# A change to a kernel

A Trainium2 kernel in raw Bass. Each change is traced through the code before it is run; then its result is given, and at the end why.

## The inputs

From the reference program:

~~~python
kernel_name = 'mk_seq_preln_d1_jaxref_r4_ad0c8f'
~~~

The reference program's inputs, by name, type and shape:

~~~text
L0_attn_x: float32 [4, 1024, 512]
L0_attn_W_xproj: float32 [96, 512]
L0_attn_W_dt: float32 [512, 64]
L0_attn_b_dt: float32 [512]
L0_attn_A_log: float32 [512, 16]
L0_attn_D_param: float32 [512]
L0_ffn_w_fc: float32 [2048, 512]
L0_ffn_w_proj: float32 [512, 2048]
~~~

## The kernel

This version passes the check below. Parts that the changes do not touch are left out, as marked.

~~~python
from contextlib import ExitStack
import concourse.bass as bass
from concourse import mybir
ALU = mybir.AluOpType
ACT = mybir.ActivationFunctionType
AX = mybir.AxisListType
F32 = mybir.dt.float32
F16 = mybir.dt.float16
P = 128
LN_EPS = 1e-5
BIT_EPS = 1e-6
QB = 128.0
def build(nc, x, wx_t, wdt_t, b_dt, a_log, d_param, w_pieces, out):
    B, L, D = x.shape
    NS = a_log.shape[2]
    R = wdt_t.shape[0]
    WP, _, F = w_pieces.shape
    ND = D // P
    CH = 512
    NT = CH // P
    HALVES = L // CH
    STEPS = NS * ND
    FC = F // P
    NB = F // 512
    TILES = B * L // P
    XRING = 4
# ... lines 27 to 37 stand in the diff
    x1c = x1_dram.rearrange("(c a p) d -> p c a d", p=P, a=NT)
    x1i = x1_dram.rearrange("(i p) d -> p i d", p=P)
    c_dram = nc.dram_tensor("c_dram", (B * HALVES, NS, CH), F32).ap()
    with ExitStack() as ctx:
        def sb(name, shape, dt=F32):
            return ctx.enter_context(nc.sbuf_tensor(name, shape, dt))
        def ps(name, shape, dt=F32):
            return ctx.enter_context(nc.psum_tensor(name, shape, dt))
        def sem(name):
# ... lines 47 to 53 stand in the diff
        dpar = sb("dpar", [P, ND])
        neg_a = sb("neg_a", [P, ND, NS])
        w = sb("w", [P, WP, F], F16)
        wsum = sb("wsum", [P, WP])
        gam = sb("gam", [P, 2])
        thr = sb("thr", [P, WP])
        nthr = sb("nthr", [P, WP])
        mhalf = sb("mhalf", [P, 4])
        ln_eps = sb("ln_eps", [P, 4])
        bit_eps = sb("bit_eps", [P, 1])
        inv_f = sb("inv_f", [P, 1])
        gsum = sb("gsum", [P, 2])
        spare = sb("spare", [P, 1])
        xa = sb("xa", [P, NT, D])
        xb = sb("xb", [P, NT, D])
        s1 = sb("s1", [P, NT * D])
        raw = sb("raw", [P, F])
        ut = sb("ut", [P, ND, CH])
# ... lines 72 to 78 stand in the diff
        hh = sb("hh", [P, 4, CH])
        pp = sb("pp", [P, 4, CH])
        hst = sb("hst", [P, STEPS])
        st6 = sb("st6", [P, NT, 6])
        mv = sb("mv", [P, NT, 2])
        rs = sb("rs", [P, NT])
        cb = sb("cb", [P, CG, NS // CG * CH])
        y = ps("y", [P, NT, 512])
        dbu = ps("dbu", [P, 2, 512])
        aux = ps("aux", [P, 2, 512])
        w_in = sem("w_in")
        xa_in = sem("xa_in")
        xb_in = sem("xb_in")
# ... lines 92 to 94 left out
        id_ready = sem("id_ready")
        prep = sem("prep")
# ... lines 97 to 102 left out
        bn_ready = sem("bn_ready")
        ve_ready = sem("ve_ready")
        rs_ready = sem("rs_ready")
        u_ready = sem("u_ready")
        aux_full = sem("aux_full")
# ... lines 108 to 114 stand in the diff
        du_ready = sem("du_ready")
        skip_done = sem("skip_done")
        bs_ready = sem("bs_ready")
        btr_done = sem("btr_done")
        exp_ready = sem("exp_ready")
        scan_done = sem("scan_done")
        prod_done = sem("prod_done")
        rtr_done = sem("rtr_done")
        x1_added = sem("x1_added")
        x1_out = sem("x1_out")
# ... lines 125 to 139 stand in the diff
                sp.dma_start(xa[:, :, :], xc[:, 0]).then_inc(xa_in, 16)
                sp.dma_start(wx[:, :, :], wx_t.rearrange("(a p) e -> p a e", p=P)).then_inc(w_in, 16)
                sp.dma_start(wdt[:, :], wdt_t).then_inc(w_in, 16)
                sp.dma_start(bdt[:, :], b_dt).then_inc(w_in, 16)
                sp.dma_start(dpar[:, :], d_param).then_inc(w_in, 16)
                sp.dma_start(neg_a[:, :, :], a_log).then_inc(w_in, 16)
                for k in range(WP):
                    if k >= CG:
                        sp.wait_ge(abs_done[0], k - CG + 1)
                    sp.dma_start(cb[:, k % CG, :], w_pieces[k]).then_inc(sum_in[k], 16)
                sp.dma_start(xb[:, :, :], xc[:, 0]).then_inc(xb_in, 16)
                sp.wait_ge(u_ready, 1)
                sp.dma_start(xa[:, :, :], xc[:, 1]).then_inc(xa_in, 16)
                def store_c(c):
                    sp.wait_ge(aux_free, c * AUXN + (AUX0 + 5))
                    sp.dma_start(c_dram[bass.ds(c, 1)].rearrange("o n t -> (o n) t"), dc[R:R + NS, :]).then_inc(c_stored, 16)
                    sp.wait_ge(c_stored, c * 16 + 16)
                def spread_c(c, g):
                    rows = c_dram[bass.ds(c, 1), g * (NS // CG):(g + 1) * (NS // CG), :]
                    sp.dma_start(cb[:, g, :], rows.rearrange("o n t -> (o n t)").partition_broadcast(P)).then_inc(cb_in[g], 16)
                store_c(0)
                sp.wait_ge(abs_done[1], WP - CG)
                for g in range(CG):
# ... lines 163 to 169 stand in the diff
                        if more:
                            sp.wait_ge(u_ready, c + 2)
                            sp.dma_start(xa[:, :, :], xc[:, bass.ds(c + 2, 1)]).then_inc(xa_in, 16)
                        if nxt:
                            store_c(c + 1)
                            for g in range(CG):
                                sp.wait_ge(prod_done, c * STEPS + (PROD0 + (g + 1) * STEPS // CG))
                                spread_c(c + 1, g)
                        sp.wait_ge(x1_added, c * NT + 2 * NT)
                        sp.dma_start(x1c[:, bass.ds(c, 1)], xb[:, :, :]).then_inc(x1_out, 16)
# ... lines 180 to 196 stand in the diff
                def rstd(c):
                    pool.wait_ge(mv_ready, c + 1)
                    nc.gpsimd.tensor_tensor(rs[:, :], mv[:, :, 1], ln_eps[:, :], ALU.add).then_inc(ve_ready, 1)
                    pool.wait_ge(ve_ready, c + 1)
                    nc.gpsimd.tensor_tensor(rs[:, :], rs[:, :], mhalf[:, :], ALU.pow).then_inc(rs_ready, 1)
                def du(c, h, a):
                    pool.wait_ge(dchain, c * 16 + (13 + a))
                    nc.gpsimd.tensor_tensor(s1[:, a * CH:(a + 1) * CH], delta[:, h, a], ut[:, a], ALU.mult).then_inc(du_ready, 1)
                rstd(0)
# ... lines 206 to 229 stand in the diff
                    act.wait_ge(sum_in[k], 16)
                    nc.scalar.activation(w[:, k], cb[:, k % CG, :], ACT.Abs, accum_out=wsum[:, k:k + 1]).then_inc(abs_done[1], 1)
                def evac_ut(c, a):
                    act.wait_ge(skip_done, c + 1)
                    act.wait_ge(aux_full, c * AUXN + (a + 1))
                    nc.scalar.activation(ut[:, a], aux[:, a % 2], ACT.Copy).then_inc(aux_free, 1)
                def evac_dc(c):
# ... lines 237 to 259 stand in the diff
                        i.then_inc(bs_ready, 1)
                def evac_dut(c, h, t):
                    act.wait_ge(aux_full, c * AUXN + (11 + t))
                    nc.scalar.activation(dut[:, h, t], aux[:, t % 2], ACT.Copy).then_inc(aux_free, 1)
                act.sem_inc(aux_free, AUX0)
                for a in range(ND):
                    evac_ut(0, a)
                evac_dc(0)
                evac_bt(0, 0)
                for a in range(ND):
# ... lines 270 to 328 stand in the diff
                    for t in range(NT):
# ... lines 330 to 346 stand in the diff
                    nc.tensor.matmul(aux[:, a % 2], wdt[:, a * P:(a + 1) * P], dc[0:R, :],
                                     start=True, stop=True).then_inc(aux_full, 1)
                def make_dut(c, t):
                    pe.wait_ge(du_ready, c * ND + ND)
                    pe.wait_ge(aux_free, c * AUXN + (11 + t))
                    for a in range(ND):
                        i = nc.tensor.transpose(aux[:, t % 2, a * P:(a + 1) * P],
                                                s1[:, a * CH + t * P:a * CH + (t + 1) * P], ident[:, :])
                    i.then_inc(aux_full, 1)
# ... lines 356 to 362 stand in the diff
                for t in range(NT):
                    make_dut(0, t)
# ... lines 365 to 419 stand in the diff
                    if t == 0:
                        dve.wait_ge(xa_in, c * 16 + 16)
                    i = nc.vector.bn_stats(st6[:, t], xa[:, t])
                    if t == NT - 1:
                        i.then_inc(bn_ready, 1)
                def aggregate(c):
                    dve.wait_ge(bn_ready, c + 1)
                    carry_wait(c)
                    for t in range(NT):
                        i = nc.vector.bn_aggr(mv[:, t], st6[:, t])
                    i.then_inc(mv_ready, 1)
                def normalise(c, t):
                    if t == 0:
                        dve.wait_ge(rs_ready, c + 1)
                        if not isinstance(c, int) or c > 0:
                            dve.wait_ge(aux_full, c * AUXN)
                    i = nc.vector.tensor_scalar(s1[:, t * D:(t + 1) * D], xa[:, t], mv[:, t, 0:1], rs[:, t:t + 1],
                                                ALU.subtract, ALU.mult)
# ... lines 438 to 459 stand in the diff
                        dve.wait_ge(raw_in, c * 16 + 16)
                    r = raw[:, q * CH:(q + 1) * CH]
                    o = w[:, bass.ds(c, 1), q * CH:(q + 1) * CH].rearrange("p o f -> p (o f)")
                    if not second:
                        nc.vector.tensor_scalar(o, r, nthr[:, bass.ds(c, 1)], None, ALU.is_lt).then_inc(below_done, 1)
                    else:
                        dve.wait_ge(below_done, c * NT + (q + 1))
                        nc.vector.scalar_tensor_tensor(o, r, thr[:, bass.ds(c, 1)], o, ALU.is_gt,
                                                       ALU.subtract).then_inc(tern_done, 1)
                for t in range(NT):
                    stats(0, t)
                aggregate(0)
                for t in range(NT):
                    normalise(0, t)
                for k in range(CG):
                    dve.wait_ge(sum_in[k], 16)
                    nc.vector.tensor_reduce(wsum[:, k:k + 1], cb[:, k], AX.X, ALU.add,
                                            apply_absolute_value=True).then_inc(abs_done[0], 1)
                for k in range(16):
                    softplus(0, 0, k)
# ... lines 480 to 487 stand in the diff
                dve.wait_ge(gam_ready, 1)
                nc.vector.tensor_scalar(gam[:, :], gsum[:, :], 1.0 / (D * F), None, ALU.mult).then_inc(gam_ready, 1)
                dve.wait_ge(gam_ready, 2)
                for k in range(WP):
                    i = nc.vector.tensor_scalar(thr[:, k:k + 1], gam[:, k // CG:k // CG + 1], BIT_EPS, 0.5, ALU.add, ALU.mult)
                i.then_inc(gam_ready, 1)
                dve.wait_ge(gam_ready, 3)
                nc.vector.tensor_scalar(nthr[:, :], thr[:, :], -1.0, None, ALU.mult).then_inc(gam_ready, 1)
                dve.wait_ge(gam_ready, 4)
# ... lines 497 to 544 stand in the diff
        lo = cf[:, 3 * F:4 * F].bitcast(F16).rearrange("p (r f) -> p r f", r=2)
        xt = xb
        xaf = xa[:, :, :].rearrange("p a d -> p (a d)")
        xq = xaf[:, 0:2 * D].rearrange("p (r d) -> p r d", r=2)
# ... lines 549 to 553 left out
        tiny = sb("tiny", [P, 4, 24])
        xst6 = sb("xst6", [P, 6])
        tb = dbu
        ob = aux
# ... lines 558 to 585 left out
        def missed(i):
            return max(0, i - (TILES - AHEAD)) if isinstance(i, int) else 0
        def t_of_x(i):
            return i if isinstance(i, int) and i < AHEAD else (i - AHEAD) * TPT + (AHEAD + HT)
# ... lines 590 to 595 left out
        with nc.Block() as block:
            def groups(eng, slot):
                with eng.Fori(0, TILES // G - 1) as g:
# ... lines 599 to 603 left out
            def _(sp):
                for i in range(XRING):
                    sp.dma_start(xt[:, i:i + 1], x1i[:, i:i + 1]).then_inc(xt_in[i], 16)
                def slot(i, j, left):
                    sp.wait_ge(res_done, i + (RES0 + 1))
                    sp.dma_start(oc[:, bass.ds(i, 1)], xt[:, j:j + 1]).then_inc(out_done, 16)
                    if not isinstance(i, int):
                        sp.wait_ge(out_done, i * 16 + 16)
                        sp.dma_start(xt[:, j:j + 1], x1i[:, bass.ds(i + XRING, 1)]).then_inc(xt_in[j], 16)
                groups(sp, slot)
                sp.wait_ge(out_done, 16 * TILES)
            @block.gpsimd
            def _(pool):
# ... lines 617 to 621 left out
                def scale_x(i, j, base, n):
# ... lines 623 to 625 left out
                    link(nc.gpsimd.tensor_tensor(r, var, ln_eps[:, 0:1], ALU.add), base)
                    link(nc.gpsimd.tensor_tensor(r, r, mhalf[:, 0:1], ALU.pow), base)
                    link(nc.gpsimd.tensor_tensor(q, r, r, ALU.mult), base)
                    link(nc.gpsimd.tensor_tensor(q, q, var, ALU.mult), base)
# ... lines 630 to 633 left out
                    nc.gpsimd.tensor_tensor(tiny[:, j, SX:SX + 1], r, gam[:, 0:1], ALU.mult).then_inc(sx_ready, 1)
                    return count[0]
                def scale_h(i, j, base, n):
# ... lines 637 to 644 left out
                    nc.gpsimd.tensor_tensor(tiny[:, j, SH:SH + 1], r, gam[:, 1:2], ALU.mult).then_inc(sh_ready, 1)
# ... lines 646 to 659 left out
            def _(act):
# ... lines 661 to 666 left out
                def centre(i, j):
# ... lines 668 to 672 left out
                    nc.scalar.activation(hb[:, j % 2], hb[:, j % 2], ACT.Identity, bias=t[:, HNEG:HNEG + 1]).then_inc(centred, 1)
# ... lines 674 to 677 left out
                def hi_x(i, j, bank):
                    act.wait_ge(t_full, t_of_x(i) + 1)
                    nc.scalar.activation(xhi[:, j % 2], tb[:, bank], ACT.Copy).then_inc(hi_done, 1)
                def hi_h(i, j, k):
                    act.wait_ge(t_full, t_of_h(i, k) + 1)
                    nc.scalar.activation(hi[:, j % 2, k * 512:(k + 1) * 512], tb[:, bank_of_h(i, j, k)],
                                         ACT.Copy).then_inc(hi_done, 1)
# ... lines 685 to 777 left out
            def _(dve):
# ... lines 779 to 785 left out
                def quantise_x(i, j, base, n, freed):
# ... lines 787 to 796 left out
                    nc.vector.tensor_scalar(t[:, XA:XA + 1], t[:, XMAX:XMAX + 1], 1.0 / QB, None,
                                            ALU.mult).then_inc(xmax_ready, 1)
                    dve.wait_ge(xmax_ready, i + 1)
                    link(nc.vector.reciprocal(t[:, XK:XK + 1], t[:, XA:XA + 1]), base)
                    nc.vector.tensor_scalar(q, q, t[:, XK:XK + 1], QB, ALU.mult, ALU.min).then_inc(xq_ready, 1)
                    return count[0]
                def quantise_h(i, j, base, n):
# ... lines 804 to 808 left out
                    nc.vector.tensor_scalar(t[:, HA:HA + 1], t[:, HMAX:HMAX + 1], 1.0 / QB, None,
                                            ALU.mult).then_inc(hmax_ready, 1)
# ... lines 811 to 813 left out
                    nc.vector.tensor_scalar(h, h, t[:, HK:HK + 1], QB, ALU.mult, ALU.min).then_inc(hq_ready, 1)
                    return count[0]
                def low_part(k, bank, hi_part, lo_part):
                    dve.wait_ge(hi_done, k + 1)
                    nc.vector.scalar_tensor_tensor(lo_part, tb[:, bank], -QB, hi_part, ALU.max, ALU.subtract).then_inc(lo_done, 1)
# ... lines 819 to 826 left out
                def slot(i, j, left):
# ... lines 828 to 838 left out
                    nc.vector.scalar_tensor_tensor(xt[:, j], ob[:, j % 2], tiny[:, j, SH:SH + 1], xt[:, j],
                                                   ALU.mult, ALU.add).then_inc(res_done, 1)
# ... lines 841 to 844 left out
def kernel(L0_attn_x, L0_attn_W_xproj, L0_attn_W_dt, L0_attn_b_dt, L0_attn_A_log, L0_attn_D_param,
# ... lines 846 to 849 left out
    wx = np.asarray(L0_attn_W_xproj)
# ... lines 851 to 872 left out
~~~

## The check

Each version is built for the chip and then run in the instruction-level simulator with its race detector on. The run must end, and the outputs must be finite and agree with the reference within bounds. A version can fail by a data race, a semaphore race, a deadlock, NaN or inf, wrong values, a read of memory that it has not written, or a refusal by the build. The simulator fills memory that was never written with NaN and refuses most reads of bytes that still belong to an earlier tile. The race detector takes semaphore waits and drains, with what follows from them, as order. Queue order serves between TensorE's matmuls and transposes, except in the row-tile case below; on another engine it does not order a compute instruction's write after an earlier compute instruction's read, whatever the distance. It also counts as data races, when nothing orders them, two engines on one PSUM bank and 32-partition quadrant, reads included; two matmuls from different row tiles of one tiling mode into one bank and quadrant; and two Pool instructions in which different Q7 cores both read or both write the same 16 partitions, the cores being counted from each operand's start partition. A wait on an engine's compute instruction covers its earlier compute instructions. Most reads of SBUF or PSUM bytes last written under another tensor's name are refused, padding included.

## Change 1, to the kernel above

~~~diff
--- before.py
+++ after.py
@@ -27,11 +27,12 @@
     BS = 3
     CG = 4
     BEHIND = 3
-    LAG = 6
-    DVE_U, DVE_SOFT, DVE_W = 7, 38, 12
-    POOL_RSTD, POOL_DU = 5, 46
-    PE_U, PE_DC, PE_B, PE_Z, PE_DU = [9, 11, 13, 15], 18, 20, [22, 24, 26, 28], [50, 52, 54, 56]
-    ACT_SOFT = 37
+    LAG = 5
+    DVE_ADD, DVE_STATS, DVE_U, DVE_W, DVE_E, DVE_LN, DVE_SKIP = 3, [0, 1, 2, 4], 8, 12, 34, 44, 53
+    SOFT_AT = [DVE_E + k for k in (0, 1, 2, 2, 3, 4, 4, 5, 6, 6, 7, 8)] + [DVE_LN + k for k in range(4)]
+    POOL_RSTD, POOL_DU = 6, 47
+    PE_SKIP, PE_U, PE_DC, PE_B, PE_Z, PE_DU = 3, [10, 12, 14, 16], [17, 19, 21, 23], 28, [29, 32, 34, 36], [51, 53, 55, 57]
+    ACT_LN = 45
     xc = x.rearrange("b l d -> (b l) d").rearrange("(c a p) d -> p c a d", p=P, a=NT)
     oc = out.rearrange("b l d -> (b l) d").rearrange("(i p) d -> p i d", p=P)
     x1_dram = nc.dram_tensor("x1_dram", (B * L, D), F32).ap()
@@ -47,7 +48,6 @@
             return ctx.enter_context(nc.semaphore(name))
         ident = sb("ident", [P, P])
         ones = sb("ones", [P, P])
-        diag_d = sb("diag_d", [P, ND, P])
         wx = sb("wx", [P, ND, R + 2 * NS])
         wdt = sb("wdt", [R, D])
         bdt = sb("bdt", [P, ND])
@@ -72,7 +72,7 @@
         delta = sb("delta", [P, 2, ND, CH])
         dut = sb("dut", [P, 2, NT, D])
         s2 = [dut[:, k].rearrange("p a d -> p (a d)") for k in range(2)]
-        dc = sb("dc", [R + NS, CH])
+        dc = sb("dc", [P, CH])
         bt = sb("bt", [P, 2, NT, NS])
         bs = sb("bs", [P, BS, NT, D])
         da = sb("da", [P, 4, CH])
@@ -108,7 +108,8 @@
         aux_free = sem("aux_free")
         c_stored = sem("c_stored")
         cb_in = [sem(f"cb_in{k}") for k in range(CG)]
-        absz_ready = sem("absz_ready")
+        z_ready = sem("z_ready")
+        ud_ready = sem("ud_ready")
         e_ready = sem("e_ready")
         l_ready = sem("l_ready")
         dchain = sem("dchain")
@@ -125,15 +126,21 @@
         state_saved = sem("state_saved")
         AUXN = 14
         BTR0, SCAN0, PROD0, RTR0, AUX0 = 8, 4, 4, 4, 2
-        def chunk(b, h):
-            return b * HALVES + h
+        assert HALVES == 2
+        LAST = B * HALVES - 1
+        def is_first(c):
+            return isinstance(c, int) and c == 0
+        def has_next(c):
+            return not (isinstance(c, int) and c == LAST)
         def carry_wait(value):
             if not isinstance(value, int):
                 nc.vector.tensor_copy(spare[:, :], ones[:, 0:1])
-        def batches(eng, batch):
+        def chunks(eng, chunk):
+            chunk(0, 0, 0)
             with eng.Fori(0, B - 1) as b:
-                batch(b, True)
-            batch(B - 1, False)
+                chunk(b * HALVES + 1, 1, b)
+                chunk(b * HALVES + 2, 0, b + 1)
+            chunk(LAST, 1, B - 1)
         with nc.Block() as block:
             @block.sync
             def _(sp):
@@ -163,7 +170,7 @@
                     spread_c(0, g)
                 def batch(b, more):
                     for h in range(HALVES):
-                        c = chunk(b, h)
+                        c = b * HALVES + h
                         nxt = h + 1 < HALVES or more
                         sp.wait_ge(tern_done, c * NT + NT)
                         sp.dma_start(raw[:, :], w_pieces[bass.ds(c, 1)].rearrange("o p f -> (o p) f")).then_inc(raw_in, 16)
@@ -180,17 +187,20 @@
                         if nxt:
                             sp.wait_ge(x1_out, c * 16 + 16)
                             sp.dma_start(xb[:, :, :], xc[:, bass.ds(c + 1, 1)]).then_inc(xb_in, 16)
-                batches(sp, batch)
+                with sp.Fori(0, B - 1) as b:
+                    batch(b, True)
+                batch(B - 1, False)
                 sp.wait_ge(x1_out, 16 * B * HALVES)
             @block.gpsimd
             def _(pool):
                 nc.gpsimd.memset(ident[:, :], 0.0).then_inc(id_ready, 1)
                 nc.gpsimd.memset(ones[:, :], 1.0).then_inc(id_ready, 1)
+                nc.gpsimd.memset(dc[:, :], 0.0).then_inc(id_ready, 1)
                 nc.gpsimd.memset(mhalf[:, :], -0.5).then_inc(const_ready, 1)
                 nc.gpsimd.memset(ln_eps[:, :], LN_EPS).then_inc(const_ready, 1)
                 nc.gpsimd.memset(bit_eps[:, :], BIT_EPS).then_inc(const_ready, 1)
                 nc.gpsimd.memset(inv_f[:, :], 1.0 / F).then_inc(const_ready, 1)
-                pool.wait_ge(id_ready, 2)
+                pool.wait_ge(id_ready, 3)
                 nc.gpsimd.affine_select(out=ident[:, :], in_=ident[:, :], compare_op=ALU.not_equal, fill=1.0,
                                         base=0, pattern=[[-1, P]], channel_multiplier=1).then_inc(id_ready, 1)
                 pool.wait_ge(const_ready, 4)
@@ -206,24 +216,22 @@
                 for a in range(ND):
                     du(0, 0, a)
                 pool.sem_inc(prod_done, PROD0)
-                def batch(b, more):
-                    for h in range(HALVES):
-                        c = chunk(b, h)
-                        nxt = h + 1 < HALVES or more
-                        for s in range(STEPS):
-                            if nxt and s == POOL_RSTD:
-                                rstd(c + 1)
-                            if nxt and POOL_DU <= s < POOL_DU + ND:
-                                du(c + 1, 1 - h, s - POOL_DU)
-                            n = s // ND
-                            per = NS // CG
-                            if s % (ND * per) == 0:
-                                pool.wait_ge(cb_in[n // per], c * 16 + 16)
-                            pool.wait_ge(scan_done, c * STEPS + (SCAN0 + s + 1))
-                            pool.wait_ge(rtr_done, c * STEPS + (s + 1))
-                            nc.gpsimd.tensor_tensor(pp[:, s % 4], hh[:, s % 4], cb[:, n // per, n % per * CH:(n % per + 1) * CH],
-                                                    ALU.mult).then_inc(prod_done, 1)
-                batches(pool, batch)
+                def chunk(c, h, b):
+                    nxt = has_next(c)
+                    for s in range(STEPS):
+                        if nxt and s == POOL_RSTD:
+                            rstd(c + 1)
+                        if nxt and POOL_DU <= s < POOL_DU + ND:
+                            du(c + 1, 1 - h, s - POOL_DU)
+                        n = s // ND
+                        per = NS // CG
+                        if s % (ND * per) == 0:
+                            pool.wait_ge(cb_in[n // per], c * 16 + 16)
+                        pool.wait_ge(scan_done, c * STEPS + (SCAN0 + s + 1))
+                        pool.wait_ge(rtr_done, c * STEPS + (s + 1))
+                        nc.gpsimd.tensor_tensor(pp[:, s % 4], hh[:, s % 4], cb[:, n // per, n % per * CH:(n % per + 1) * CH],
+                                                ALU.mult).then_inc(prod_done, 1)
+                chunks(pool, chunk)
             @block.scalar
             def _(act):
                 def magnitudes(k):
@@ -237,23 +245,23 @@
                     act.wait_ge(aux_full, c * AUXN + 5)
                     if not isinstance(c, int) or c > 0:
                         act.wait_ge(c_stored, c * 16)
-                    nc.scalar.activation(dc[:, :], aux[0:R + NS, 0], ACT.Copy).then_inc(aux_free, 1)
+                    nc.scalar.activation(dc[0:R + 2 * NS, :], aux[0:R + 2 * NS, 0], ACT.Copy).then_inc(aux_free, 1)
                 def evac_bt(c, h):
                     act.wait_ge(aux_full, c * AUXN + 6)
-                    nc.scalar.activation(bt[:, h], aux[:, 1, 0:NT * NS].rearrange("p (a n) -> p a n", a=NT),
+                    nc.scalar.activation(bt[:, h], aux[:, 1].rearrange("p (a n) -> p a n", a=NT)[:, :, R + NS:R + 2 * NS],
                                          ACT.Copy).then_inc(aux_free, 1)
                 def evac_z(c, h, a):
                     act.wait_ge(aux_full, c * AUXN + (7 + a))
+                    nc.scalar.activation(delta[:, h, a], aux[:, a % 2], ACT.Identity, bias=bdt[:, a:a + 1]).then_inc(z_ready, 1)
                     nc.scalar.activation(s2[h][:, a * CH:(a + 1) * CH], aux[:, a % 2], ACT.Abs,
-                                         bias=bdt[:, a:a + 1]).then_inc(absz_ready, 1)
-                    nc.scalar.activation(delta[:, h, a], aux[:, a % 2], ACT.Identity, bias=bdt[:, a:a + 1]).then_inc(aux_free, 1)
+                                         bias=bdt[:, a:a + 1]).then_inc(aux_free, 1)
                 def exp_z(c, h, a):
-                    act.wait_ge(absz_ready, c * ND + (a + 1))
+                    act.wait_ge(aux_free, c * AUXN + (AUX0 + 7 + a))
                     nc.scalar.activation(s1[:, a * CH:(a + 1) * CH], s2[h][:, a * CH:(a + 1) * CH], ACT.Exp,
                                          scale=-1.0).then_inc(e_ready, 1)
-                def log_z(c, h):
-                    act.wait_ge(e_ready, c * ND + ND)
-                    nc.scalar.activation(s2[h], s1[:, :], ACT.Ln, bias=1.0).then_inc(l_ready, 1)
+                def log_z(c):
+                    act.wait_ge(dchain, c * 16 + 11)
+                    nc.scalar.activation(s1[:, :], s1[:, :], ACT.Ln, bias=1.0).then_inc(l_ready, 1)
                 def scale_b(h, n, t):
                     i = nc.scalar.activation(bs[:, n % BS, t], dut[:, h, t], ACT.Copy, scale=bt[:, h, t, n:n + 1])
                     if t == NT - 1:
@@ -270,59 +278,57 @@
                     evac_z(0, 0, a)
                 for a in range(ND):
                     exp_z(0, 0, a)
-                log_z(0, 0)
+                log_z(0)
                 act.wait_ge(w_in, 5 * 16)
                 nc.scalar.activation(neg_a[:, :, :], neg_a[:, :, :], ACT.Exp).then_inc(prep, 1)
                 for k in range(CG, WP):
                     magnitudes(k)
                 for t in range(NT):
                     evac_dut(0, 0, t)
-                def batch(b, more):
-                    for h in range(HALVES):
-                        c = chunk(b, h)
-                        nxt = h + 1 < HALVES or more
-                        act.wait_ge(aux_free, c * AUXN + (AUX0 + AUXN))
-                        for s in range(STEPS):
-                            n, a = divmod(s, ND)
-                            if nxt:
-                                k = s - LAG
-                                if k in PE_U:
-                                    evac_ut(c + 1, PE_U.index(k))
-                                if k == PE_DC:
-                                    evac_dc(c + 1)
-                                if k == PE_B:
-                                    evac_bt(c + 1, 1 - h)
-                                if k in PE_Z:
-                                    evac_z(c + 1, 1 - h, PE_Z.index(k))
-                                if k - 1 in PE_Z:
-                                    exp_z(c + 1, 1 - h, PE_Z.index(k - 1))
-                                if s == ACT_SOFT:
-                                    log_z(c + 1, 1 - h)
-                                if k in PE_DU:
-                                    evac_dut(c + 1, 1 - h, PE_DU.index(k))
-                            if s == 0:
-                                act.wait_ge(btr_done, c * STEPS + BTR0)
-                                for t in range(NT):
-                                    scale_b(h, 0, t)
-                            act.wait_ge(scan_done, c * STEPS + (s + 1))
-                            nc.scalar.activation(da[:, s % 4], delta[:, h, a], ACT.Exp,
-                                                 scale=neg_a[:, a, n:n + 1]).then_inc(exp_ready, 1)
-                            if n + 1 < NS:
-                                if a == 0:
-                                    act.wait_ge(btr_done, c * STEPS + (s + BTR0 - 4))
-                                scale_b(h, n + 1, a)
+                def chunk(c, h, b):
+                    nxt = has_next(c)
+                    act.wait_ge(aux_free, c * AUXN + (AUX0 + AUXN))
+                    for s in range(STEPS):
+                        n, a = divmod(s, ND)
                         if nxt:
-                            for k in PE_DU:
-                                if k + LAG >= STEPS:
-                                    evac_dut(c + 1, 1 - h, PE_DU.index(k))
+                            k = s - LAG
+                            if k in PE_U:
+                                evac_ut(c + 1, PE_U.index(k))
+                            if k == PE_DC[-1]:
+                                evac_dc(c + 1)
+                            if k == PE_B:
+                                evac_bt(c + 1, 1 - h)
+                            if k in PE_Z:
+                                evac_z(c + 1, 1 - h, PE_Z.index(k))
+                            if k - 1 in PE_Z:
+                                exp_z(c + 1, 1 - h, PE_Z.index(k - 1))
+                            if s == ACT_LN:
+                                log_z(c + 1)
+                            if k in PE_DU:
+                                evac_dut(c + 1, 1 - h, PE_DU.index(k))
+                        if s == 0:
+                            act.wait_ge(btr_done, c * STEPS + BTR0)
+                            for t in range(NT):
+                                scale_b(h, 0, t)
+                        act.wait_ge(scan_done, c * STEPS + (s + 1))
+                        nc.scalar.activation(da[:, s % 4], delta[:, h, a], ACT.Exp,
+                                             scale=neg_a[:, a, n:n + 1]).then_inc(exp_ready, 1)
+                        if n + 1 < NS:
+                            if a == 0:
+                                act.wait_ge(btr_done, c * STEPS + (s + BTR0 - 4))
+                            scale_b(h, n + 1, a)
+                    if nxt:
+                        for k in PE_DU:
+                            if k + LAG >= STEPS:
+                                evac_dut(c + 1, 1 - h, PE_DU.index(k))
                 act.wait_ge(prep, 2)
-                batches(act, batch)
+                chunks(act, chunk)
             @block.tensor
             def _(pe):
                 pe.sem_inc(rtr_done, RTR0)
                 pe.sem_inc(btr_done, BTR0)
                 pe.sem_inc(skip_done, 1)
-                pe.wait_ge(id_ready, 3)
+                pe.wait_ge(id_ready, 4)
                 def make_ut(c, a):
                     pe.wait_ge(u_ready, c + 1)
                     pe.wait_ge(aux_free, c * AUXN + (a + 1))
@@ -330,17 +336,18 @@
                         i = nc.tensor.transpose(aux[:, a % 2, t * P:(t + 1) * P],
                                                 s1[:, t * D + a * P:t * D + (a + 1) * P], ident[:, :])
                     i.then_inc(aux_full, 1)
-                def make_dc(c):
-                    pe.wait_ge(aux_free, c * AUXN + (AUX0 + 4))
-                    for a in range(ND):
-                        i = nc.tensor.matmul(aux[0:R + NS, 0], wx[:, a, 0:R + NS], ut[:, a], start=(a == 0), stop=(a == ND - 1))
-                    i.then_inc(aux_full, 1)
+                def make_dc(c, a):
+                    if a == 0:
+                        pe.wait_ge(aux_free, c * AUXN + (AUX0 + 3))
+                    if a == ND - 1:
+                        pe.wait_ge(aux_free, c * AUXN + (AUX0 + 4))
+                    i = nc.tensor.matmul(aux[0:R + 2 * NS, 0], wx[:, a], ut[:, a], start=(a == 0), stop=(a == ND - 1))
+                    if a == ND - 1:
+                        i.then_inc(aux_full, 1)
                 def make_bt(c):
-                    pe.wait_ge(aux_free, c * AUXN + (AUX0 + 4))
+                    pe.wait_ge(aux_free, c * AUXN + (AUX0 + 5))
                     for t in range(NT):
-                        for a in range(ND):
-                            i = nc.tensor.matmul(aux[:, 1, t * NS:(t + 1) * NS], ut[:, a, t * P:(t + 1) * P],
-                                                 wx[:, a, R + NS:R + 2 * NS], start=(a == 0), stop=(a == ND - 1))
+                        i = nc.tensor.transpose(aux[:, 1, t * P:(t + 1) * P], dc[:, t * P:(t + 1) * P], ident[:, :])
                     i.then_inc(aux_full, 1)
                 def make_z(c, a):
                     pe.wait_ge(aux_free, c * AUXN + (7 + a))
@@ -356,7 +363,8 @@
                 for a in range(ND):
                     make_ut(0, a)
                 pe.wait_ge(w_in, 5 * 16)
-                make_dc(0)
+                for a in range(ND):
+                    make_dc(0, a)
                 make_bt(0)
                 for a in range(ND):
                     make_z(0, a)
@@ -365,55 +373,58 @@
                 pe.wait_ge(abs_done[0], CG)
                 pe.wait_ge(abs_done[1], WP - CG)
                 nc.tensor.matmul(y[:, 0, 0:WP], ones[:, :], wsum[:, :], start=True, stop=True).then_inc(gam_psum, 1)
-                pe.wait_ge(prep, 3)
+                pe.wait_ge(prep, 2)
                 pe.wait_ge(gam_ready, 1)
-                def batch(b, more):
-                    for h in range(HALVES):
-                        c = chunk(b, h)
-                        nxt = h + 1 < HALVES or more
-                        def spread_b(s):
-                            n, a = divmod(s, ND)
-                            pe.wait_ge(bs_ready, c * NS + (n + 1))
-                            pe.wait_ge(scan_done, c * STEPS + (SCAN0 + s - 1))
-                            for t in range(NT):
-                                i = nc.tensor.transpose(dbu[:, s % 2, t * P:(t + 1) * P],
-                                                        bs[:, n % BS, t, a * P:(a + 1) * P], ident[:, :])
-                            i.then_inc(btr_done, 1)
-                        def skip():
-                            for t in range(NT):
-                                pe.wait_ge(x1_added, c * NT + (t + 1))
-                                for a in range(ND):
-                                    i = nc.tensor.matmul(y[:, t, a * P:(a + 1) * P], ut[:, a, t * P:(t + 1) * P],
-                                                         diag_d[:, a], start=(a == 0), stop=False, skip_group_check=True)
-                            i.then_inc(skip_done, 1)
-                        def gather(s):
-                            n, a = divmod(s, ND)
-                            pe.wait_ge(prod_done, c * STEPS + (PROD0 + s + 1))
-                            for t in range(NT):
-                                i = nc.tensor.matmul(y[:, t, a * P:(a + 1) * P], pp[:, s % 4, t * P:(t + 1) * P],
-                                                     ident[:, :], is_transpose=True, start=False,
-                                                     stop=(s == STEPS - 1), skip_group_check=True)
-                            i.then_inc(rtr_done, 1)
-                        for s in range(STEPS):
-                            spread_b(s)
-                            if s == 2:
-                                skip()
-                            if s >= BEHIND:
-                                gather(s - BEHIND)
-                            if nxt:
-                                if s in PE_U:
-                                    make_ut(c + 1, PE_U.index(s))
-                                if s == PE_DC:
-                                    make_dc(c + 1)
-                                if s == PE_B:
-                                    make_bt(c + 1)
-                                if s in PE_Z:
-                                    make_z(c + 1, PE_Z.index(s))
-                                if s in PE_DU:
-                                    make_dut(c + 1, PE_DU.index(s))
+                def chunk(c, h, b):
+                    nxt = has_next(c)
+                    def spread_b(s):
+                        n, a = divmod(s, ND)
+                        pe.wait_ge(bs_ready, c * NS + (n + 1))
+                        pe.wait_ge(scan_done, c * STEPS + (SCAN0 + s - 1))
+                        for t in range(NT):
+                            i = nc.tensor.transpose(dbu[:, s % 2, t * P:(t + 1) * P],
+                                                    bs[:, n % BS, t, a * P:(a + 1) * P], ident[:, :])
+                        i.then_inc(btr_done, 1)
+                    def skip():
+                        pe.wait_ge(ud_ready, c * ND + ND)
+                        for t in range(NT):
+                            pe.wait_ge(x1_added, c * NT + (t + 1))
+                            for a in range(ND):
+                                i = nc.tensor.matmul(y[:, t, a * P:(a + 1) * P], ut[:, a, t * P:(t + 1) * P],
+                                                     ident[:, :], is_transpose=True, start=(a == 0), stop=False,
+                                                     skip_group_check=True)
+                        i.then_inc(skip_done, 1)
+                    def gather(c, s):
+                        n, a = divmod(s, ND)
+                        pe.wait_ge(prod_done, c * STEPS + (PROD0 + s + 1))
+                        for t in range(NT):
+                            i = nc.tensor.matmul(y[:, t, a * P:(a + 1) * P], pp[:, s % 4, t * P:(t + 1) * P],
+                                                 ident[:, :], is_transpose=True, start=False,
+                                                 stop=(s == STEPS - 1), skip_group_check=True)
+                        i.then_inc(rtr_done, 1)
+                    for s in range(STEPS):
+                        spread_b(s)
+                        if s == PE_SKIP:
+                            skip()
+                        if s >= BEHIND:
+                            gather(c, s - BEHIND)
+                        elif not is_first(c):
+                            gather(c - 1, s - BEHIND + STEPS)
+                        if nxt:
+                            if s in PE_U:
+                                make_ut(c + 1, PE_U.index(s))
+                            if s in PE_DC:
+                                make_dc(c + 1, PE_DC.index(s))
+                            if s == PE_B:
+                                make_bt(c + 1)
+                            if s in PE_Z:
+                                make_z(c + 1, PE_Z.index(s))
+                            if s in PE_DU:
+                                make_dut(c + 1, PE_DU.index(s))
+                    if not nxt:
                         for s in range(STEPS - BEHIND, STEPS):
-                            gather(s)
-                batches(pe, batch)
+                            gather(c, s)
+                chunks(pe, chunk)
             @block.vector
             def _(dve):
                 def stats(c, t):
@@ -438,22 +449,33 @@
                     if t == NT - 1:
                         i.then_inc(u_ready, 1)
                 def softplus(c, h, k):
-                    op, a = divmod(k, ND)
+                    a, op = divmod(k, 3) if k < 3 * ND else (k - 3 * ND, 3)
                     z = delta[:, h, a]
                     e = s1[:, a * CH:(a + 1) * CH]
                     r = s2[h][:, a * CH:(a + 1) * CH]
                     if op == 0:
+                        dve.wait_ge(e_ready, c * ND + (a + 1))
+                        i = nc.vector.tensor_scalar(r, e, 1.0, 1.0, ALU.add, ALU.subtract)
+                    if op == 1:
+                        dve.wait_ge(dchain, c * 16 + (3 * a + 1))
+                        i = nc.vector.tensor_tensor(r, e, r, ALU.subtract)
+                    if op == 2:
+                        dve.wait_ge(dchain, c * 16 + (3 * a + 2))
+                        dve.wait_ge(z_ready, c * ND + (a + 1))
+                        i = nc.vector.scalar_tensor_tensor(z, z, 0.0, r, ALU.max, ALU.add)
+                    if op == 3:
+                        dve.wait_ge(dchain, c * 16 + (3 * a + 3))
                         dve.wait_ge(l_ready, c + 1)
-                        i = nc.vector.scalar_tensor_tensor(z, z, 0.0, r, ALU.max, ALU.add)
-                    else:
-                        dve.wait_ge(dchain, c * 16 + (k - ND + 1))
-                    if op == 1:
-                        i = nc.vector.tensor_scalar(r, e, 1.0, 1.0, ALU.add, ALU.subtract)
-                    if op == 2:
-                        i = nc.vector.tensor_tensor(r, e, r, ALU.subtract)
-                    if op == 3:
-                        i = nc.vector.tensor_tensor(z, z, r, ALU.add)
+                        i = nc.vector.tensor_tensor(z, z, e, ALU.add)
                     i.then_inc(dchain, 1)
+                def scale_u(c, a):
+                    dve.wait_ge(du_ready, c * ND + (a + 1))
+                    nc.vector.tensor_scalar(ut[:, a], ut[:, a], dpar[:, a:a + 1], None, ALU.mult).then_inc(ud_ready, 1)
+                def add_x(c):
+                    dve.wait_ge(xb_in, c * 16 + 16)
+                    dve.wait_ge(rtr_done, c * STEPS + (RTR0 + STEPS))
+                    for t in range(NT):
+                        nc.vector.tensor_tensor(xb[:, t], y[:, t], xb[:, t], ALU.add).then_inc(x1_added, 1)
                 def ternarise(c, k):
                     q, second = divmod(k, 2)
                     if k == 0:
@@ -480,8 +502,7 @@
                 dve.wait_ge(prep, 1)
                 nc.vector.tensor_scalar(neg_a[:, :, :], neg_a[:, :, :], -1.0, None, ALU.mult).then_inc(prep, 1)
                 for a in range(ND):
-                    i = nc.vector.tensor_scalar(diag_d[:, a], ident[:, :], dpar[:, a:a + 1], None, ALU.mult)
-                i.then_inc(prep, 1)
+                    scale_u(0, a)
                 dve.wait_ge(gam_psum, 1)
                 nc.vector.tensor_reduce(gsum[:, :], y[:, 0, 0:WP].rearrange("p (k q) -> p k q", k=2), AX.X,
                                         ALU.add).then_inc(gam_ready, 1)
@@ -497,48 +518,42 @@
                 dve.sem_inc(scan_done, SCAN0)
                 dve.sem_inc(x1_added, NT)
                 dve.sem_inc(tern_done, NT)
-                def batch(b, more):
-                    for h in range(HALVES):
-                        c = chunk(b, h)
-                        nxt = h + 1 < HALVES or more
-                        def add_x(cc):
-                            dve.wait_ge(xb_in, cc * 16 + 16)
-                            dve.wait_ge(rtr_done, cc * STEPS + (RTR0 + STEPS))
-                            for t in range(NT):
-                                nc.vector.tensor_tensor(xb[:, t], y[:, t], xb[:, t], ALU.add).then_inc(x1_added, 1)
-                        if h > 0:
-                            dve.wait_ge(state_saved, b * NS + NS)
-                        for s in range(STEPS):
-                            n, a = divmod(s, ND)
-                            if h > 0 and s == 2:
-                                add_x(c - 1)
-                            if nxt:
-                                if s < 2:
-                                    stats(c + 1, 2 * s)
-                                    stats(c + 1, 2 * s + 1)
-                                if s == 3:
-                                    aggregate(c + 1)
-                                if DVE_U <= s < DVE_U + 2:
-                                    normalise(c + 1, 2 * (s - DVE_U))
-                                    normalise(c + 1, 2 * (s - DVE_U) + 1)
-                                if DVE_SOFT <= s < DVE_SOFT + 8:
-                                    softplus(c + 1, 1 - h, 2 * (s - DVE_SOFT))
-                                    softplus(c + 1, 1 - h, 2 * (s - DVE_SOFT) + 1)
-                            if DVE_W <= s < DVE_W + 8:
-                                ternarise(c, s - DVE_W)
-                            if h == 0 and a == 0 and n > 0:
-                                dve.wait_ge(state_saved, b * NS + n)
-                            dve.wait_ge(exp_ready, c * STEPS + (s + 1))
-                            dve.wait_ge(btr_done, c * STEPS + (BTR0 + s + 1))
-                            dve.wait_ge(prod_done, c * STEPS + (s + 1))
-                            nc.vector.tensor_tensor_scan(hh[:, s % 4], da[:, s % 4], dbu[:, s % 2],
-                                                         hst[:, s:s + 1] if h > 0 else 0.0,
-                                                         ALU.mult, ALU.add).then_inc(scan_done, 1)
-                            if h + 1 < HALVES and a == ND - 1:
-                                dve.wait_ge(scan_done, c * STEPS + (SCAN0 + s + 1))
-                                nc.vector.tensor_copy(hst[:, n * ND:(n + 1) * ND], hh[:, :, CH - 1]).then_inc(state_saved, 1)
-                    add_x(chunk(b, HALVES - 1))
-                batches(dve, batch)
+                def chunk(c, h, b):
+                    nxt = has_next(c)
+                    if h > 0:
+                        dve.wait_ge(state_saved, b * NS + NS)
+                    for s in range(STEPS):
+                        n, a = divmod(s, ND)
+                        if s == DVE_ADD and not is_first(c):
+                            add_x(c - 1)
+                        if nxt:
+                            if s in DVE_STATS:
+                                stats(c + 1, DVE_STATS.index(s))
+                            if s == DVE_STATS[-1] + 1:
+                                aggregate(c + 1)
+                            if DVE_U <= s < DVE_U + 2:
+                                normalise(c + 1, 2 * (s - DVE_U))
+                                normalise(c + 1, 2 * (s - DVE_U) + 1)
+                            for k, at in enumerate(SOFT_AT):
+                                if s == at:
+                                    softplus(c + 1, 1 - h, k)
+                            if DVE_SKIP <= s < DVE_SKIP + ND:
+                                scale_u(c + 1, s - DVE_SKIP)
+                        if DVE_W <= s < DVE_W + 8:
+                            ternarise(c, s - DVE_W)
+                        if h == 0 and a == 0 and n > 0:
+                            dve.wait_ge(state_saved, b * NS + n)
+                        dve.wait_ge(exp_ready, c * STEPS + (s + 1))
+                        dve.wait_ge(btr_done, c * STEPS + (BTR0 + s + 1))
+                        dve.wait_ge(prod_done, c * STEPS + (s + 1))
+                        nc.vector.tensor_tensor_scan(hh[:, s % 4], da[:, s % 4], dbu[:, s % 2],
+                                                     hst[:, s:s + 1] if h > 0 else 0.0,
+                                                     ALU.mult, ALU.add).then_inc(scan_done, 1)
+                        if h + 1 < HALVES and a == ND - 1:
+                            dve.wait_ge(scan_done, c * STEPS + (SCAN0 + s + 1))
+                            nc.vector.tensor_copy(hst[:, n * ND:(n + 1) * ND], hh[:, :, CH - 1]).then_inc(state_saved, 1)
+                chunks(dve, chunk)
+                add_x(LAST)
         cf = cb[:, :, :].rearrange("p g f -> p (g f)")
         hb = cf[:, 0:2 * F].rearrange("p (r f) -> p r f", r=2)
         hi = cf[:, 2 * F:3 * F].bitcast(F16).rearrange("p (r f) -> p r f", r=2)
~~~

### Trace

1. Hunks in order.
 - Constants: LAG 6→5; new step positions, and PE_DC becomes a list.
 - diag_d is removed; dc grows from R+NS rows to P rows, with the same bytes per partition.
 - absz_ready is removed; z_ready and ud_ready are added. `batches` becomes `chunks` (chunk 0, pairs in a Fori, LAST); SP keeps its own batch loop.
 - Pool: a memset of dc, id_ready 3 before the select; product loop re-nested.
 - ACT: dc is R+2*NS rows, bt comes from transposed dc, evac_z is reordered, and Ln is in place on s1.
 - PE: make_dc is split over four steps, make_bt transposes dc, skip transposes a scaled ut, and the last three gathers move into the next chunk.
 - DVE: softplus is reordered, scale_u is new, and add_x sits at step 3 of the next chunk.

2. Chunk enumeration. Chunk 0, then b*2+1 and b*2+2 for b up to B-2 (last value 2B-2), then LAST=2B-1. All chunks appear once. `has_next` is False only for LAST and `is_first` True only for int 0. The b given to state_saved is 0, then (b, b+1), then B-1, which equals c//2 each time. SP visits the same c with the same counts.

3. id_ready and prep. Pool makes three increments, waits 3, and the select makes 4; PE waits 4. prep: ACT gives 1, DVE's neg_a gives 2, and PE now waits 2, matching the lost diag increment. Does ACT's write of dc race with Pool's memset? `act.wait_ge(aux_full, c * AUXN + 5)` follows PE, which waited id_ready 4. That is ordered.

4. dc and bt. `aux[0:R + 2 * NS, 0]` goes to dc rows 0 to R+2*NS-1; higher rows stay zero from the memset, so the full-height transpose reads only written bytes. Each 128-column block of aux bank 1 holds dc.T, and columns R+NS:R+2*NS are the B columns formerly computed directly. make_bt waits AUX0+5, the count after evac_dc. Overwriting dc in the next chunk waits on aux_full from a make_dc that is behind the older make_bt and make_z on PE, plus c_stored. The TensorE page of the Trainium skill says matmuls complete in program order, so that wait covers them.

5. Split make_dc. Steps 17, 19, 21, 23, start only at a=0, one bank: aux 0. Could another matmul clear its bits meanwhile? The nearest make_ut is a=3 at step 16, bank 1; make_bt is step 28. Transposes between go to dbu and y. The PSUM page of the Trainium skill limits the clearing to the output's own bank, so the partial sum survives. a=0 waits AUX0+3: evac_ut 0, 1, 2 are done, so bank 0 is free and ut 0..2 present; a=3 waits AUX0+4.

6. aux totals per chunk: 4 ut, 1 dc, 1 bt, 4 z, 4 dut = 14 = AUXN. evac_z now increments after its second read, so make_z(2), waiting 9 = AUX0+7, sees z0 fully read. exp_z waits AUX0+7+a, exactly the count after its own Abs write.

7. Softplus. k=3a+op for k<12, then op 3. The waits 3a+1, 3a+2, 3a+3 each name the predecessor. log_z overwrites s1 after dchain 11: k=0..10, and the last reader of e before Ln is k=10 (a=3, op 1). k=11 reads only r and z. Op 3 adds s1 after l_ready. The sum is max(z,0) + (e-((e+1)-1)) + ln(1+e), as before. Pool's `13 + a` is op 3 of the same a, so its overwrite of s1[a] follows the read.

8. Can that order stall in a chunk? DVE k=0 at step 34 needs ACT's exp_z at step 35; ACT gets there past exp 34, which asks for 31 real scans, and 34 are done. k=3 at 36 needs ACT 38, past exp 37, asking 34 scans; 36 are done. Its make_z(1) at PE 32 waits evac_bt at ACT 33, past exp 32, asking 29. k=6 at 38 needs ACT 40 (36 scans asked, 38 done). k=9 at 40 needs ACT 42 (38 asked, 40 done), with make_z(3) at PE 36 after evac_z(1) at ACT 37. Op 3 at 44 needs log_z at ACT 45: 41 asked, 44 done. dchain 11 came at step 41. No cycle.

9. scale_u writes ut in place. Readers of the old value: make_dc, closed through aux_full, the z path and dchain; du, closed by `dve.wait_ge(du_ready, c * ND + (a + 1))`. make_bt no longer reads ut. DVE 53..56 waits Pool 47..50, whose dchain values come at DVE 44..47. PE's skip waits `ud_ready, c * ND + ND`. The next evac_ut waits skip_done c+1 (initial 1), hence the previous skip. In the prologue, dpar is loaded before ACT's w_in 80, and DVE reaches scale_u(0) after prep 1.

10. skip as transposes. y[t, a block] = (ut*D).T, the same product as diag_d gave. The first transpose in each bank clears its bits, so a=1..3 overwrite clear columns and later gathers add. The PSUM page says an fp32 transpose sets the bit; the outputs here are F32.

11. Moved gathers. PE at steps 0, 1, 2 of chunk c runs 61, 62, 63 of c-1. Pool's product 63 needs real rtr 62, so gather 61, at PE step 0; that step waits only for bs_ready of the new chunk. ACT's first scale_b waits aux_free, complete by ACT step 62, and all old btr. Product (c,0) needs gather 62 at PE 1, and (c,1) needs 63 at PE 2, which wants scan (c,0) first; that scan needs only product (c-1,60). (c,2) needs gather (c,0), after skip at PE 3. The scan 3 behind add_x is not needed by spread_b(3), which asks for scans 0 and 1. It flows.

12. Is y shared safely at step 3? add_x(c-1) waits `(c-1)*STEPS + RTR0 + STEPS`, all gathers. skip writes bank t after `x1_added, c * NT + (t + 1)`, which with the initial NT means add_x(c-1) has read bank t. DVE in bank t+1 and PE in bank t are different banks. LAST does gathers 61..63 itself, then add_x(LAST).

13. SP. x1_added c*NT+2*NT is now met at step 3 of chunk c+1; raw for c+1 follows, wanted at step 12. The cb rows and xa for c+1 and c+2 come before that wait. No cycle.

14. Statistics. stats at 0, 1, 2, 4, aggregate at 5, rstd before Pool product 6, normalise at 8 and 9, make_ut from 10. For the int c+1=1 carry_wait adds nothing, but the bn_ready wait still covers earlier DVE work. s1 is overwritten only after aux_full (c+1)*14, past make_dut. hst: the scan_done and state_saved waits are kept.

15. Second phase and lines left out: whether any hidden line names diag_d or absz_ready cannot be seen; no printed one does.

16. Weighing: no fault follows from the printed lines. The riskiest new access is scale_u's in-place write of ut, closed by the du_ready wait and, for PE, ud_ready. Next is the gather carried into the next chunk, closed by add_x's rtr_done wait. The forecast is a pass, with residual doubt over unseen lines and builder checks.

Verdict before the run: it passes the check (chance of passing: 85 in 100).

### Result

The version passed the check.

## Why change 1 passed

A near version failed with a data race:

~~~text
RaceCondition: Serialization hazard (Pool instruction with Q7 core 6 writing SBUF partitions 96-111 then Pool instruction with Q7 core 0 writing SBUF partitions 96-111): the earlier instruction is Pool instruction #6 and engine Pool is only synchronized with Pool instructions through #4 when the current instruction issues; two Q7 cores both reading, or both writing, the same 16 SBUF partitions at the same time can corrupt data and hang the Pool engine (seen on trn2 hardware). Make the Pool engine wait for the earlier instruction's completion before it issues the current one.
Earlier instruction:
[cut]
~~~

From that version to this one:

~~~diff
--- before.py
+++ after.py
@@ -196,5 +196,5 @@
                 nc.gpsimd.memset(ident[:, :], 0.0).then_inc(id_ready, 1)
                 nc.gpsimd.memset(ones[:, :], 1.0).then_inc(id_ready, 1)
-                nc.gpsimd.memset(dc[R + 2 * NS:P, :], 0.0).then_inc(id_ready, 1)
+                nc.gpsimd.memset(dc[:, :], 0.0).then_inc(id_ready, 1)
                 nc.gpsimd.memset(mhalf[:, :], -0.5).then_inc(const_ready, 1)
                 nc.gpsimd.memset(ln_eps[:, :], LN_EPS).then_inc(const_ready, 1)
~~~

The easiest place to break is Pool's new memset of `dc`. The message gives the rule: two Q7 cores must not both write the same 16 partitions without a wait between them. The cores are counted from each operand's start partition.

The near version wrote `dc[R + 2 * NS:P, :]`. Core 0 writing partitions 96-111 fits a start at 96. A start-0 memset has core 6 on those partitions. The earlier instruction is cut from the message; it is likely the `ones` memset just before, with `ident` another candidate. That these are different tensors does not help, because the rule goes by partition. `pool.wait_ge(id_ready, 3)` comes only after all the memsets, so it separates none of them.

`nc.gpsimd.memset(dc[:, :], 0.0)` starts at 0, so core 6 has 96-111 in `ident`, `ones`, `dc` and the later constants alike, and that pairing is gone.

The full memset now also covers rows that ACT writes later. ACT's `act.wait_ge(aux_full, c * AUXN + 5)` follows PE work behind `pe.wait_ge(id_ready, 4)`, so that write is ordered. The upper rows remain zero for the 128-row transposes.

On a chip. No chip run of this version is shown, and a pass in the simulator leaves that open.

The trace in hindsight. The pass was forecast, but no step tested the memset's start partition against the Q7 cores. Step 3 decided the rest of that place: the count of 4 and the order of ACT's write to `dc`.

Step 11 is false in "that step waits only for bs_ready of the new chunk". PE step 0 also has `pe.wait_ge(scan_done, c * STEPS + (SCAN0 + s - 1))`. At s=0 that is c*64+3, so with SCAN0 = 4 it asks for c*64-1 real scans, through scan 62 of c-1. That scan needs 59 of the chunk's products, so no cycle arises. Step 11 also miscounts the gathers that Pool waits for. With RTR0 = 4, `pool.wait_ge(rtr_done, c * STEPS + (s + 1))` makes product 63 ask for 60 real gathers of its chunk, through gather 59, and not for 62. Products (c,0), (c,1) and (c,2) need gathers 60, 61 and 62 of c-1, and gather (c,0) is first needed by product (c,4). The true waits are weaker than the trace's, so its conclusion stands. The recounts in steps 6, 8 and 12 hold.

The run settles step 15's doubt about hidden uses of removed names for this build.

To carry over. When a Pool memset is added beside others with no wait between, compare the operands' start partitions: a shifted start can put different Q7 cores on the same 16 partitions, even in different tensors.
